# A change to a kernel

A Trainium2 kernel in Tile for eight cores. Each change is traced through the code before it is run; then its result is given, and at the end why.

## The inputs

From the reference program:

~~~python
kernel_name = 'mk_flamingo_gated_d2_seqx_r8_d9e3c0'
~~~

The reference program's inputs, by name, type and shape, before any split over the cores:

~~~text
x: bfloat16 [4, 256, 128]
ctx_1024: bfloat16 [4, 256, 128]
g_xattn: bfloat16 [2]
g_ffn: bfloat16 [2]
L0_xattn_W_q: bfloat16 [128, 128]
L0_xattn_W_k: bfloat16 [128, 128]
L0_xattn_W_v: bfloat16 [128, 128]
L0_xattn_b_v: bfloat16 [128]
L0_xattn_W_o: bfloat16 [128, 128]
L0_xattn_b_o: bfloat16 [128]
L0_ffn_A: bfloat16 [6, 100, 16]
L0_ffn_B: bfloat16 [6, 16, 128]
L0_ffn_w_gate: bfloat16 [128, 6]
L0_ffn_wt_w: bfloat16 [128, 128]
L0_ffn_wt_b: bfloat16 [128]
L0_ffn_wd_w: bfloat16 [128, 128]
L0_ffn_wd_b: bfloat16 [128]
L0_ffn_scale: bfloat16 [1]
L1_xattn_Wq: bfloat16 [128, 512]
L1_xattn_Wk: bfloat16 [128, 512]
L1_xattn_Wv: bfloat16 [128, 512]
L1_xattn_Wo: bfloat16 [512, 128]
L1_xattn_bo: bfloat16 [128]
L1_ffn_W1: bfloat16 [8, 128, 512]
L1_ffn_b1: bfloat16 [8, 512]
L1_ffn_W2: bfloat16 [8, 512, 128]
L1_ffn_b2: bfloat16 [8, 128]
L1_ffn_Wr: bfloat16 [128, 8]
L1_ffn_br: bfloat16 [8]
L1_ffn_gamma: bfloat16 [128]
L1_ffn_beta: bfloat16 [128]
~~~

## The kernel

This version passes the check below. Parts that the changes do not touch are left out, as marked.

~~~python
import numpy as np
import ml_dtypes
import concourse.tile as tile
import concourse.bass as bass
from concourse import mybir
from concourse.libnrt import (
    PhysicalAddress,
    get_dma_mask_from_physical,
    logical_to_physical_core_id,
)
F32 = mybir.dt.float32
BF16 = mybir.dt.bfloat16
U32 = mybir.dt.uint32
I32 = mybir.dt.int32
U8 = mybir.dt.uint8
ACT = mybir.ActivationFunctionType
ALU = mybir.AluOpType
AX = mybir.AxisListType
ET = mybir.EngineType
NEG = -1.0e30
LOGEPS = float(np.log(np.finfo(np.float32).eps))
EXPZERO = -87.33654
SUM_LO, SUM_HI = 1.0e-30, 1.0e30
WARM0 = 5
def input_shard_spec():
    return {
        "x": (("core_a", "core_b"), None, None),
        "ctx_1024": (("core_a", "core_b"), None, None),
    }
def _consts():
    bf = ml_dtypes.bfloat16
    m = np.full((128, 2, 256), NEG, np.float32)
    key = np.arange(128)[:, None]
    for h in range(2):
        row = 2 * np.arange(128)[None, :] + h
        for kb in range(2):
# ... lines 37 to 50 left out
def kernel(tc, ins, outs):
# ... lines 52 to 54 left out
    msk_d = nc.inline_tensor(msk_np, name="msk_tab")
    f32c_d = nc.inline_tensor(f_np, name="f32c_tab")
    sp, act, pool = nc.sync, nc.scalar, nc.gpsimd
    ve, pe = nc.vector, nc.tensor
    with (
        tc.tile_pool(name="w", bufs=1) as W,
        tc.tile_pool(name="wk", bufs=2) as K,
        tc.tile_pool(name="psS", bufs=4, space=bass.MemoryType.PSUM) as PS,
        tc.tile_pool(name="psC", bufs=2, space=bass.MemoryType.PSUM) as PC,
        tc.tile_pool(name="psP", bufs=2, space=bass.MemoryType.PSUM) as PP,
        tc.manual_schedule(engines={ET.PE, ET.Activation, ET.DVE, ET.Pool}),
    ):
        def wt(shape, dt, name):
            return W.tile(shape, dt, name=name)
        def load(name, shape, ap, eng, dt=BF16):
            t = wt(shape, dt, "t_" + name)
            eng.dma_start(out=t[:], in_=ap)
            return t
# ... lines 73 to 77 left out
        cst = wt([128, 256], BF16, "cst")
        ones = cst[:, 128:256]
        ident = cst[:, 0:128]
        pool.memset(ones, 1.0)
        pool.affine_select(ident, ones, pattern=[[1, 128]], compare_op=ALU.is_equal, fill=0.0, base=0, channel_multiplier=-1)
        xall = load("xall", [128, 2, 128], ins["x"][0].rearrange("(p s) d -> p s d", s=2), sp)
        act.preload_act_table_set("natural_log_exp_and_others")
        ctx = load("ctx", [128, 2, 128], ins["ctx_1024"][0].rearrange("(t p) d -> p t d", p=128), act)
        wk0 = load("wk0", [128, 128], ins["L0_xattn_W_k"][:, :], sp)
        fc = load("fc", [128, 24], f32c_d[:, :], sp, F32)
        wq0 = load("wq0", [128, 128], ins["L0_xattn_W_q"][:, :], sp)
        mall = load("mall", [128, 2, 256], msk_d[:, :, :], sp)
        warm_ps = PC.tile([128, 512], F32, name="warm_ps", tag="c")
        def warmup(n, cols=512):
            for _ in range(n):
                pe.matmul(warm_ps[:, 0:cols], warm[:, 0:128], warm[:, 0:cols], start=True, stop=True)
# ... lines 94 to 97 left out
        pid_pe = nc.tensor.partition_id()
        h_pe = nc.tensor.snap(pid_pe % 2)
        warmup(1, 128)
        wv0 = load("wv0", [128, 128], ins["L0_xattn_W_v"][:, :], sp)
# ... lines 102 to 104 left out
        fB = load("fB", [96, 128], ins["L0_ffn_B"].rearrange("e r c -> (e r) c"), sp)
        wdw = load("wdw", [128, 128], ins["L0_ffn_wd_w"][:, :], sp)
        wtw = load("wtw", [128, 128], ins["L0_ffn_wt_w"][:, :], sp)
        wo0 = load("wo0", [128, 128], ins["L0_xattn_W_o"][:, :], sp)
        wg = load("wg", [128, 6], ins["L0_ffn_w_gate"][:, :], sp)
        wk1 = load("wk1", [128, 512], ins["L1_xattn_Wk"][:, :], sp)
        wq1 = load("wq1", [128, 512], ins["L1_xattn_Wq"][:, :], sp)
        wv1 = load("wv1", [128, 512], ins["L1_xattn_Wv"][:, :], sp)
        wo1 = load("wo1", [128, 4, 128], ins["L1_xattn_Wo"].rearrange("(c p) d -> p c d", p=128), sp)
        w1 = load("w1", [128, 8, 512], ins["L1_ffn_W1"].rearrange("e d f -> d e f"), sp)
        w2 = load("w2", [128, 32, 128], ins["L1_ffn_W2"].rearrange("e (k p) d -> p (e k) d", p=128), sp)
        b1 = load("b1", [1, 4096], ins["L1_ffn_b1"].rearrange("e f -> (e f)").unsqueeze(0), sp)
        bdm = fc[0:96, 16:22]
        fsc = load("fsc", [128, 1], ins["L0_ffn_scale"][:].unsqueeze(0).to_broadcast([128, 1]), pool)
        bv0 = load("bv0", [128, 1], ins["L0_xattn_b_v"][:].unsqueeze(1), pool)
        bo0 = load("bo0", [1, 128], ins["L0_xattn_b_o"][:].unsqueeze(0), pool)
        wtb = load("wtb", [128, 1], ins["L0_ffn_wt_b"][:].unsqueeze(1), pool)
        wdb = load("wdb", [1, 128], ins["L0_ffn_wd_b"][:].unsqueeze(0), pool)
        V9 = wt([128, 2, 16, 9], BF16, "V9")
        pool.memset(V9[:], 1.0)
        PBt = []
        for g in range(4):
            pb = wt([128, 4, 128], BF16, f"pB{g}")
            pool.memset(pb[:, :, 0:64], 0.0)
            PBt.append(pb)
        bo1 = load("bo1", [128, 128], ins["L1_xattn_bo"][:].unsqueeze(0).to_broadcast([128, 128]), pool)
        wr = load("wr", [128, 8], ins["L1_ffn_Wr"][:, :], pool)
        br = load("br", [1, 8], ins["L1_ffn_br"][:].unsqueeze(0), pool)
        b2 = load("b2", [1, 1024], ins["L1_ffn_b2"].rearrange("e f -> (e f)").unsqueeze(0), pool)
        gam = load("gam", [128, 128], ins["L1_ffn_gamma"][:].unsqueeze(0).to_broadcast([128, 128]), pool)
        bet = load("bet", [128, 128], ins["L1_ffn_beta"][:].unsqueeze(0).to_broadcast([128, 128]), pool)
        lgs = wt([128, 8], F32, "lgs")
        pool.memset(lgs[:], -3.0e38)
        VW = wt([100, 6, 129], BF16, "VW")
        pool.memset(VW[:], 1.0)
        tg = wt([128, 4], F32, "tg")
        fs2 = wt([128, 1], F32, "fs2")
        bo0s = wt([1, 128], BF16, "bo0s")
        wdbs = wt([1, 128], BF16, "wdbs")
        VO = wt([128, 2, 8, 129], BF16, "VO")
# ... lines 145 to 152 left out
        def pool_after_tg():
            ve.tensor_tensor(fs2[:], fsc[:], tg[:, 2:3], ALU.mult)
            ve.tensor_scalar(bo0s[:], bo0[:], tg[0:1, 0:1], None, ALU.mult)
            ve.tensor_scalar(wdbs[:], wdb[:], fs2[0:1, :], None, ALU.mult)
            pool.memset(VO[:, :, :, 128:129], 1.0)
            pool.tensor_scalar(bo1s[:], bo1[:], tg[:, 1:2], None, ALU.mult)
            pool.memset(gat[:], 0.0)
        def pool_late():
            pool.memset(onef[:], 1.0)
            pool.tensor_scalar(wrf[:], wr[:], 1.0 / 256.0, None, ALU.mult)
            pool.tensor_scalar(brf[:], br[:], 0.5, None, ALU.mult)
            pool.tensor_scalar(gamf[:], gam[:], tg[:, 3:4], None, ALU.mult)
            pool.tensor_scalar(betf[:], bet[:], tg[:, 3:4], None, ALU.mult)
        def cc_ps(name, shape=(128, 512), dt=F32):
            return PC.tile(list(shape), dt, name=name, tag="c")
        def pp_ps(name, shape=(128, 512), dt=F32):
            return PP.tile(list(shape), dt, name=name, tag="p")
        def s_ps(name, shape=(128, 512)):
            return PS.tile(list(shape), F32, name=name, tag="s")
        def ln_stats(src, name, hook=None):
            st = K.tile([128, 6], F32, name="st_" + name, tag="st")
            mv = W.tile([128, 2], F32, name="mv_" + name)
            rs = W.tile([128, 1], F32, name="rs_" + name)
            ve.bn_stats(st[:], src)
            if hook:
                hook()
            ve.bn_aggr(mv[:], st[:])
            act.activation(rs[:], mv[:, 1:2], ACT.Ln, bias=eps_t, scale=1.0)
            act.activation(rs[:], rs[:], ACT.Exp, scale=-0.5)
            return mv, rs
        def layernorm(src, name, hook=None):
            mv, rs = ln_stats(src, name, hook)
            xn = K.tile([128, 128], BF16, name="xn_" + name, tag="xn")
            ve.tensor_scalar(xn[:], src, mv[:, 0:1], rs[:], ALU.subtract, ALU.mult)
            return xn, mv, rs
        def to_T(src, name):
            pt = cc_ps("pT_" + name, (128, 128), BF16)
            pe.transpose(pt[:], src, ident)
            t = W.tile([128, 128], BF16, name="T_" + name)
            ve.tensor_copy(t[:], pt[:])
            return t
# ... lines 194 to 197 left out
        okc = wt([128, 3], BF16, "okc")
        ctxT_ps = cc_ps("ctxT_ps", (128, 2, 128), BF16)
        for t in range(2):
            pe.transpose(ctxT_ps[:, t, :], ctx[:, t, :], ident)
        xsl = xall[:, bass.ds(h_ve, 1), :].rearrange("p s d -> p (s d)")
        xn1, _, _ = layernorm(xsl, "s1")
        ctxT = wt([128, 256], BF16, "ctxT")
        act.copy(ctxT[:], ctxT_ps[:].rearrange("p t k -> p (t k)"))
        xT = to_T(xn1[:], "s1")
        kT_ps = [pp_ps(f"kT_ps{i}") for i in range(2)]
        kT4 = wt([128, 4, 256], BF16, "kT4")
        pe.matmul(kT_ps[0][:, 0:256], wk0[:], ctxT[:], start=True, stop=True)
        q_ps = cc_ps("q_ps")
        pe.matmul(q_ps[:, 0:128], wq0[:], xT[:], start=True, stop=True)
        pe.matmul(kT_ps[1][:, 0:256], wk0[:], ctxT[:], start=True, stop=True)
        for v in (0, 1, 3):
            act.activation(kT4[:, v, :], kT_ps[0][:, 0:256], ACT.Copy, scale=fc[:, v:v + 1])
        qT = wt([128, 128], BF16, "qT")
        ve.tensor_copy(qT[:], q_ps[:, 0:128])
        ve.tensor_scalar(kT4[:, 2, :], kT_ps[1][:, 0:256], fc[:, 2:3], None, ALU.mult)
        mh = mall[:, bass.ds(h_pe, 1), :]
        mk0 = mh[:, :, 0:64].to_broadcast([128, 4, 64])
        mk1 = mh[:, :, 192:256].to_broadcast([128, 4, 64])
        sA = [s_ps(f"sA{g}", (128, 4, 128)) for g in range(4)]
        def maskA(g):
            pe.matmul(sA[g][:, :, 0:64], ident, mk0, start=True, stop=False, skip_group_check=True)
        maskA(0)
        act.activation(tg[:, 0:2], gx[:], ACT.Exp, scale=2.0)
        act.activation(tg[:, 2:4], gf[:], ACT.Exp, scale=2.0)
        for g in range(1, 4):
            maskA(g)
        PA = [wt([128, 4, 128], BF16, f"pA{g}") for g in range(4)]
        for v in (0, 2, 1, 3):
            for g in range(4):
                r = slice(32 * g, 32 * g + 32)
                pe.matmul(sA[g][:, v, :], kT4[r, v, 0:128], qT[r, :], start=False, stop=(v == 3), skip_group_check=True)
        for g in range(4):
            act.activation(PA[g][:], sA[g][:], ACT.Exp, scale=sc1)
        v_ps = pp_ps("v_ps")
        for kb in range(2):
            pe.matmul(v_ps[:, kb * 128:(kb + 1) * 128], ctxT[:, kb * 128:(kb + 1) * 128], wv0[:], start=True, stop=True)
        ve.tensor_copy(V9[:, :, :, 0:8], v_ps[:, 0:256].rearrange("p (k h d) -> p k h d", k=2, h=16))
        xo = wt([128, 128], BF16, "xo")
        ve.tensor_copy(xo[:], xsl)
        ve.tensor_scalar(tg[:], tg[:], 1.0, None, ALU.add)
        ve.reciprocal(tg[:], tg[:])
        ve.tensor_scalar(tg[:], tg[:], -2.0, 1.0, ALU.mult, ALU.add)
        pool_after_tg()
        aT_ps = pp_ps("aT_ps", (96, 100), BF16)
        pe.transpose(aT_ps[:], fA[:].rearrange("l e r -> l (e r)"), ident[0:100, 0:100])
        aTd = wt([96, 6, 100], BF16, "aTd")
        ve.tensor_tensor(aTd[:], aT_ps[:].unsqueeze(1).to_broadcast([96, 6, 100]), bdm.unsqueeze(2).to_broadcast([96, 6, 100]), ALU.mult)
        wdT_ps = pp_ps("wdT_ps", (128, 128), BF16)
        pe.transpose(wdT_ps[:], wdw[:], ident)
        wdTs = wt([128, 128], BF16, "wdTs")
        ve.tensor_scalar(wdTs[:], wdT_ps[:], fs2[:], None, ALU.mult)
        wo0s = wt([128, 128], BF16, "wo0s")
        ve.tensor_scalar(wo0s[:], wo0[:], tg[:, 0:1], None, ALU.mult)
        sB = []
        for gp in range(2):
            for g in (2 * gp, 2 * gp + 1):
                t = s_ps(f"sB{g}", (128, 4, 64))
                pe.matmul(t[:], ident, mk1, start=True, stop=False, skip_group_check=True)
                sB.append(t)
            for v in range(4):
                for g in (2 * gp, 2 * gp + 1):
                    r = slice(32 * g, 32 * g + 32)
                    pe.matmul(sB[g][:, v, :], kT4[r, v, 128:256], qT[r, 64:128], start=False, stop=(v == 3), skip_group_check=True)
            for g in (2 * gp, 2 * gp + 1):
                act.activation(PBt[g][:, :, 64:128], sB[g][:], ACT.Exp, scale=sc1)
        po1 = cc_ps("po")[:, 0:144].rearrange("p (h d) -> p h d", h=16)
        for h in range(16):
            pe.matmul(po1[:, h, :], PA[h // 4][:, h % 4, :], V9[:, 0, h, :], start=(h == 0), stop=False, skip_group_check=True)
        w_ps1 = s_ps("w_ps")
        pe.matmul(w_ps1[:, 0:128], ident, xo[:], start=True, stop=False)
        pe.matmul(w_ps1[:, 0:128], bv0[:].to_broadcast([128, 128]), wo0s[:], start=False, stop=False)
        pe.matmul(w_ps1[:, 0:128], ones[0:1, :], bo0s[:], start=False, stop=False)
        for h in range(16):
            pe.matmul(po1[:, h, :], PBt[h // 4][:, h % 4, :], V9[:, 1, h, :], start=False, stop=True, skip_group_check=True)
        TOK = wt([128, 6, 100], BF16, "TOK")
        ww = wt([128, 128], BF16, "ww")
        wo1s = wt([128, 4, 128], BF16, "wo1s")
        def pc_TOK():
            for hf in range(2):
                tk_ps = pp_ps(f"tk_ps{hf}")
                pe.matmul(tk_ps[:, 0:300], fB[:], aTd[:, hf * 3:hf * 3 + 3, :], start=True, stop=True)
                act.copy(TOK[:, hf * 3:hf * 3 + 3, :], tk_ps[:, 0:300].rearrange("p (e l) -> p e l", e=3))
            ww_ps = cc_ps("ww_ps")
            pe.matmul(ww_ps[:, 0:128], wtw[:], wdTs[:], start=True, stop=True)
            ve.tensor_copy(ww[:], ww_ps[:, 0:128])
        kT3 = wt([128, 4, 256], BF16, "kT3")
        vT3 = wt([128, 4, 256], BF16, "vT3")
        wqT = wt([128, 4, 128], BF16, "wqT")
        G = wt([128, 8, 256], BF16, "G")
        def pc_T(dst, wsrc, c2, nm, ev):
            k_ps = pp_ps(f"{nm}{c2}")
            for ci in range(2):
                c = 2 * c2 + ci
                pe.matmul(k_ps[:, ci * 256:(ci + 1) * 256], wsrc[:, c * 128:(c + 1) * 128], ctxT[:], start=True, stop=True)
            ev(dst[:, 2 * c2:2 * c2 + 2, :], k_ps[:].rearrange("p (c k) -> p c k", c=2))
        def pc_wqT(ev):
            wqT_ps = pp_ps("wqT_ps", (128, 4, 128), BF16)
            for c in range(4):
                pe.transpose(wqT_ps[:, c, :], wq1[:, c * 128:(c + 1) * 128], ident)
            ev(wqT[:], wqT_ps[:])
        def pc_VW(hf, ev):
            vw_ps = pp_ps(f"vw_ps{hf}", (100, 3, 128))
            for e3 in range(3):
                e = hf * 3 + e3
                pe.matmul(vw_ps[:, e3, :], TOK[:, e, :], ww[:], start=(e3 == 0), stop=False, skip_group_check=True)
                pe.matmul(vw_ps[:, e3, :], wtb[:].to_broadcast([128, 100]), wdTs[:], start=False, stop=True, skip_group_check=True)
            act.activation(VW[:, hf * 3:hf * 3 + 3, 0:128], vw_ps[:], ACT.Copy, scale=fc[0:100, 14:15])
        def pc_G(c2, par, ev, alloc=pp_ps):
            r = slice(64 * par, 64 * par + 64)
            g_ps = alloc(f"g_ps{c2}{par}")
            for ci in range(2):
                c = 2 * c2 + ci
                pe.matmul(g_ps[:, ci * 256:(ci + 1) * 256], wqT[r, c, :], kT3[r, c, :], start=True, stop=True)
            gv = G[:].rearrange("p (c t) k -> p t c k", t=2)[:, par, 2 * c2:2 * c2 + 2, :]
            ev(gv, g_ps[:].rearrange("p (c k) -> p c k", c=2))
        def pc_VO(kb, par, ev):
            r = slice(64 * par, 64 * par + 64)
            o_ps = pp_ps(f"vo_ps{kb}{par}")
            for c in range(4):
                pe.matmul(o_ps[:, c * 128:(c + 1) * 128], vT3[r, c, kb * 128:(kb + 1) * 128], wo1s[r, c, :], start=True, stop=True)
            vv = VO[:].rearrange("p b (c t) k -> p b t c k", t=2)[:, kb, par, :, 0:128]
            ev(vv, o_ps[:].rearrange("p (c k) -> p c k", c=4))
        AC, VC = act.copy, ve.tensor_copy
        def s1_tail(po, z, fill=(), w_ps=None):
            fill = list(fill) + [lambda: None] * 3
            rec = K.tile([128, 16], F32, name="rec1" + z)[:] if z else chk[:, 0:16]
            ve.reciprocal(rec, po[:, :, 8])
            at = K.tile([128, 16, 8], BF16, name="at1" + z)
            ve.tensor_tensor(at[:], po[:, :, 0:8], rec.unsqueeze(2).to_broadcast([128, 16, 8]), ALU.mult)
            if w_ps is None:
                w_ps = s_ps("w_ps" + z)
                pe.matmul(w_ps[:, 0:128], ident, xo[:], start=True, stop=False)
                pe.matmul(w_ps[:, 0:128], bv0[:].to_broadcast([128, 128]), wo0s[:], start=False, stop=False)
                pe.matmul(w_ps[:, 0:128], ones[0:1, :], bo0s[:], start=False, stop=False)
            fill[0]()
            atT = to_T(at[:].rearrange("p h d -> p (h d)"), "at1" + z)
            fill[1]()
            pe.matmul(w_ps[:, 0:128], atT[:], wo0s[:], start=False, stop=True)
            fill[2]()
            return w_ps[:, 0:128]
        x1p = s1_tail(po1, "", [
            pc_TOK,
            lambda: pc_T(kT3, wk1, 0, "k3_ps", AC),
            lambda: pc_T(kT3, wk1, 1, "k3_ps", AC),
        ], w_ps1)
        ve.tensor_scalar(wo1s[:], wo1[:], tg[:, 1:2], None, ALU.mult)
        def stage2(x1p, z):
            fast = not z
            x1 = W.tile([128, 128], F32, name="x1" + z)
            xn2, mv2, rs2 = layernorm(x1p, "s2" + z, lambda: act.copy(x1[:], x1p))
            rt = K.tile([128, 3], F32, name="rt" + z)
            pool.tensor_tensor(rt[:, 0:1], rs2[:], tg[:, 2:3], ALU.mult)
            pool.tensor_tensor(rt[:, 1:2], rt[:, 0:1], mv2[:, 0:1], ALU.mult)
            pool.tensor_scalar(rt[:, 2:3], rt[:, 0:1], 1.0, None, ALU.add)
            base1 = K.tile([128, 128], F32, name="base1" + z)
            pool.tensor_scalar(base1[:], x1[:], rt[:, 2:3], rt[:, 1:2], ALU.mult, ALU.subtract)
            if fast:
                pc_wqT(AC)
                pc_VW(0, AC)
                pc_VW(1, AC)
                pc_G(0, 0, AC, s_ps)
            x2T = to_T(xn2[:], "s2" + z)
            lg_ps = cc_ps("lg_ps" + z)
            pe.matmul(lg_ps[:, 0:6], x2T[:], wg[:], start=True, stop=True)
            ve.tensor_copy(lgs[:, 0:6], lg_ps[:, 0:6])
            mx8 = K.tile([128, 8], F32, name="mx8" + z)
            ix8 = K.tile([128, 8], U32, name="ix8" + z)
            ve.max(mx8[:], lgs[:])
            ve.max_index(ix8[:], mx8[:], lgs[:])
            ixf = K.tile([128, 1], F32, name="ixf" + z)
            ve.tensor_copy(ixf[:], ix8[:, 0:1])
            mkE = K.tile([128, 6], BF16, name="mkE" + z)
            ve.tensor_scalar(mkE[:], fc[:, 8:14], ixf[:], NEG, ALU.not_equal, ALU.mult)
            PT2 = K.tile([100, 6, 128], BF16, name="PT2" + z)
            s2h = []
            if fast:
                for hf in range(2):
                    s2 = s_ps(f"s2_{hf}", (100, 3, 128))
                    for e3 in range(3):
                        pe.matmul(s2[:, e3, :], TOK[:, hf * 3 + e3, :], x2T[:], start=(e3 == 0), stop=False, skip_group_check=True)
                    s2h.append(s2)
            dx_ps = cc_ps("dx_ps" + z)
            pe.matmul(dx_ps[:, 0:128], ones[0:1, :], wdbs[:], start=True, stop=False)
            pe.matmul(dx_ps[:, 0:128], x2T[:], wdTs[:], start=False, stop=True)
            if fast:
                pc_G(0, 1, AC)
                for hf in range(2):
                    s2 = s2h[hf]
                    for e3 in range(3):
                        e = hf * 3 + e3
                        pe.matmul(s2[:, e3, :], mkE[:, e:e + 1].to_broadcast([128, 100]), ident, start=False, stop=(e3 == 2), skip_group_check=True)
                    act.activation(PT2[:, hf * 3:hf * 3 + 3, :], s2[:], ACT.Exp, bias=fc[0:100, 6:7], scale=sc2)
                base2 = K.tile([128, 128], F32, name="base2")
                ve.tensor_tensor(base2[:], dx_ps[:, 0:128], base1[:], ALU.add)
                pc_G(1, 0, VC)
                pc_T(vT3, wv1, 0, "v3_ps", AC)
            else:
                m2 = K.tile([128, 3], F32, name="m2" + z)
                for hf in range(2):
                    s2 = s_ps(f"s2_{hf}" + z)[:, 0:300].rearrange("p (e l) -> p e l", e=3)
                    pe.matmul(s2, x2T[:], TOK[:, hf * 3:hf * 3 + 3, :], start=True, stop=False)
                    pe.matmul(s2, ident, mkE[:, hf * 3:hf * 3 + 3].unsqueeze(2).to_broadcast([128, 3, 100]), start=False, stop=True)
                    ve.tensor_reduce(m2[:, hf:hf + 1], s2, op=ALU.max, axis=AX.XY)
                    s2h.append(s2)
                ve.tensor_tensor(m2[:, 2:3], m2[:, 0:1], m2[:, 1:2], ALU.max)
                ve.tensor_scalar(m2[:, 2:3], m2[:, 2:3], -sc2, None, ALU.mult)
                P2 = K.tile([128, 6, 100], BF16, name="P2" + z)
                for hf in range(2):
                    act.activation(P2[:, hf * 3:hf * 3 + 3, :], s2h[hf], ACT.Exp, bias=m2[:, 2:3], scale=sc2)
                for hf in range(2):
                    tp = pp_ps(f"tp2_{hf}" + z, (128, 3, 128), BF16)
                    for e3 in range(3):
                        pe.transpose(tp[0:100, e3, :], P2[:, hf * 3 + e3, :], ident)
                    ve.tensor_copy(PT2[:, hf * 3:hf * 3 + 3, :], tp[0:100, :, :])
# ... lines 417 to 419 left out
            rec2 = K.tile([128, 1], F32, name="rec2" + z)[:] if z else chk[:, 16:17]
            ve.reciprocal(rec2, d_ps[:, 128:129])
            x2 = W.tile([128, 128], F32, name="x2" + z)
            if fast:
                ve.scalar_tensor_tensor(x2[:], d_ps[:, 0:128], rec2, base2[:], ALU.mult, ALU.add)
                dd = K.tile([128, 128], F32, name="dd")
                pool.tensor_tensor(dd[:], x2[:], base1[:], ALU.subtract)
                lim = K.tile([128, 2], F32, name="lim")
# ... lines 428 to 431 left out
            else:
                dx = K.tile([128, 128], F32, name="dx" + z)
                ve.tensor_copy(dx[:], dx_ps[:, 0:128])
                dd = K.tile([128, 128], F32, name="dd" + z)
                ve.scalar_tensor_tensor(dd[:], d_ps[:, 0:128], rec2, dx[:], ALU.mult, ALU.add)
                lim = K.tile([128, 3], F32, name="lim" + z)
# ... lines 438 to 441 left out
                gm = K.tile([128, 128], U8, name="gm" + z)
                ve.tensor_scalar(gm[:], dd[:], lim[:, 0:1], lim[:, 1:2], ALU.mult, ALU.is_lt)
                le = K.tile([128, 128], F32, name="le" + z)
# ... lines 445 to 447 left out
                ve.tensor_tensor(x2[:], dd[:], base1[:], ALU.add)
            return x2
        chkd = []
        x2 = stage2(x1p, "")
        pool_late()
        def stage3(x2, z):
            fast = not z
            acc = [K.tile([128, 128], F32, name=f"acc{i}" + z) for i in range(2)]
            pool.tensor_tensor(acc[0][:], x2[:], bo1s[:], ALU.add)
            if fast:
                pc_T(vT3, wv1, 1, "v3_ps", AC)
                pc_G(1, 1, AC)
                pc_VO(0, 0, AC)
            xn3, _, _ = layernorm(x2[:], "s3" + z)
            if fast:
                pc_VO(1, 0, VC)
                pc_VO(0, 1, AC)
                pc_VO(1, 1, AC)
            x3T = to_T(xn3[:], "s3" + z)
            P3 = []
            if fast:
                def scores3(hp):
                    s3 = s_ps(f"s3_{hp}", (128, 2, 2, 128))
                    for hi in range(2):
                        for kb in range(2):
                            pe.matmul(s3[:, hi, kb, :], G[:, 2 * hp + hi, kb * 128:(kb + 1) * 128], x3T[:], start=True, stop=True)
                    p3 = K.tile([128, 2, 2, 128], BF16, name=f"p3_{hp}", tag=f"p3_{hp}")
                    act.activation(p3[:], s3[:], ACT.Exp, scale=sc3)
                    P3.append(p3)
                dd, lim = chkd[0]
                ddo = K.tile([128, 128], BF16, name="ddo")
# ... lines 479 to 482 left out
            x3 = W.tile([128, 128], F32, name="x3" + z)
            for hp in range(4):
# ... lines 485 to 487 left out
                else:
                    p3 = K.tile([128, 2, 2, 128], BF16, name=f"p3_{hp}" + z, tag="p3" + z)
                    rec3 = K.tile([128, 2], F32, name=f"rec3_{hp}" + z, tag="rec3" + z)[:]
# ... lines 491 to 493 left out
                    m3 = K.tile([128, 2], F32, name=f"m3_{hp}" + z, tag="m3" + z)
                    ve.tensor_reduce(m3[:], s3[:], op=ALU.max, axis=AX.X)
                    ve.tensor_scalar(m3[:], m3[:], -sc3, None, ALU.mult)
                    pq = K.tile([128, 2, 256], BF16, name=f"pq3_{hp}" + z, tag="pq3" + z)
# ... lines 498 to 529 left out
        okt = K.tile([128, 25], BF16, name="okt")
        okt2 = K.tile([128, 25], BF16, name="okt2")
        def stage4a(x3, z):
# ... lines 533 to 546 left out
            su = K.tile([128, 1], F32, name="su" + z)
# ... lines 548 to 557 left out
        with tc.collective(replica_groups=groups, shared_outs=[every[:], gat[:]], sems=2) as cc:
            flag = nc.values_load(fli[0:1, 0:1], min_val=0, max_val=1)
            with tc.If(flag == 1):
# ... lines 561 to 564 left out
                mq = K.tile([128, 256], F32, name="mq" + z)
                ve.tensor_copy(mq[:], s1[:, 0:256])
                po_sb = K.tile([128, 16, 9], F32, name="po_sb" + z)
                with tc.For_i(0, 4, 1) as v:
                    kv = K.tile([128, 256], BF16, name="kv" + z)
                    ve.tensor_copy(kv[:], kT4[:, bass.ds(v, 1), :].rearrange("p o k -> p (o k)"))
                    vv = K.tile([128, 2, 4, 9], BF16, name="vv" + z)
                    for kb in range(2):
                        ve.tensor_copy(vv[:, kb], V9[:, kb].rearrange("p (g v) d -> p v g d", g=4)[:, bass.ds(v, 1), :, :].rearrange("p o g d -> p (o g) d"))
                    po_ps = cc_ps("po" + z)[:, 0:36].rearrange("p (g d) -> p g d", g=4)
                    for g in range(4):
# ... lines 576 to 578 left out
                        sm = K.tile([128, 256], F32, name=f"sm1_{g}" + z, tag="sm1" + z)
                        ve.tensor_tensor(sm[:], mq[:], s1b[:, 0:256], ALU.add)
                        m1 = K.tile([128, 1], F32, name=f"m1_{g}" + z, tag="m1" + z)
                        ve.tensor_reduce(m1[:], sm[:], op=ALU.max, axis=AX.X)
                        ve.tensor_scalar(m1[:], m1[:], -sc1, None, ALU.mult)
                        pq = K.tile([128, 256], BF16, name=f"pq1_{g}" + z, tag="pq1" + z)
# ... lines 585 to 588 left out
                        pt1 = K.tile([128, 2, 128], BF16, name=f"pt1_{g}" + z, tag="pt1" + z)
# ... lines 590 to 602 left out
            lg4 = K.tile([1, 8], F32, name="lg4")
            ve.tensor_tensor(lg4[:], ev[:, 0, 0, :], ev[:, 0, 1, :], ALU.add)
            m4 = K.tile([1, 8], F32, name="m4")
            i4 = K.tile([1, 8], U32, name="i4")
# ... lines 607 to 613 left out
            for k in range(2):
# ... lines 615 to 621 left out
                hT.append(K.tile([128, 4, 128], BF16, name=f"hT{k}"))
            z4 = K.tile([1, 8], F32, name="z4")
            ve.tensor_scalar(z4[:], m4[:], m4[:, 0:1], None, ALU.subtract)
            th = K.tile([1, 8], F32, name="th")
            act.activation(th[:], z4[:], ACT.Tanh, scale=0.5)
            dn = K.tile([1, 8], F32, name="dn")
            ve.tensor_scalar(dn[:], th[:], -1.0, 1.0, ALU.mult, ALU.add)
            ve.reciprocal(dn[:], dn[:])
            ex = K.tile([1, 8], F32, name="ex")
            zs = K.tile([1, 1], F32, name="zs")
            ve.scalar_tensor_tensor(ex[:], th[:], 1.0, dn[:], ALU.add, ALU.mult, accum_out=zs[:])
            ve.reciprocal(zs[:], zs[:])
            pd = K.tile([1, 1], F32, name="pd")
            ve.tensor_scalar(pd[:], ex[:, 0:1], ex[:, 1:2], zs[:], ALU.subtract, ALU.mult)
            act.activation(hT[0][:], hs[0][:], ACT.Gelu)
            th2 = K.tile([1, 1], F32, name="th2")
            act.activation(th2[:], pd[:], ACT.Tanh, scale=0.5)
            ge = act.activation(hT[1][:], hs[1][:], ACT.Gelu)
            cw = K.tile([1, 2], F32, name="cw")
# ... lines 641 to 644 left out
            cwb = K.tile([128, 2], F32, name="cwb")
            ve.tensor_copy(cwb[:], cw_ps[:, 0:2])
            y = None
            for k in range(2):
# ... lines 649 to 653 left out
                yk = K.tile([128, 128], F32, name=f"y{k}")
# ... lines 655 to 658 left out
            yg = K.tile([128, 128], F32, name="yg")
# ... lines 660 to 676 left out
        gv = gat[:].rearrange("p b s d -> p b (s d)")
        sp.dma_start(out=ov[:, 0:2, :], in_=gv[:, 0:2, :])
        act.dma_start(out=ov[:, 2:4, :], in_=gv[:, 2:4, :])
~~~

## The check

Each version is built for the chip and then run in the instruction-level simulator with its race detector on. The run must end, and the outputs must be finite and agree with the reference within bounds. A version can fail by a data race, a semaphore race, a deadlock, NaN or inf, wrong values, a read of memory that it has not written, or a refusal by the build. The simulator fills memory that was never written with NaN and refuses most reads of bytes that still belong to an earlier tile. Tile gives a tile its slot at its first write; tiles of one tag take their slots in the order in which the code first writes them, while other ready work may be reordered; a deadlock over slots is found when the kernel is built.

## Change 1, to the kernel above

~~~diff
--- before.py
+++ after.py
@@ -80,13 +80,15 @@
         ident = cst[:, 0:128]
         pool.memset(ones, 1.0)
         pool.affine_select(ident, ones, pattern=[[1, 128]], compare_op=ALU.is_equal, fill=0.0, base=0, channel_multiplier=-1)
+        negid = wt([128, 128], BF16, "negid")
+        ve.tensor_scalar(negid[:], ident, NEG, None, ALU.mult)
         xall = load("xall", [128, 2, 128], ins["x"][0].rearrange("(p s) d -> p s d", s=2), sp)
         act.preload_act_table_set("natural_log_exp_and_others")
         ctx = load("ctx", [128, 2, 128], ins["ctx_1024"][0].rearrange("(t p) d -> p t d", p=128), act)
         wk0 = load("wk0", [128, 128], ins["L0_xattn_W_k"][:, :], sp)
+        mall = load("mall", [128, 2, 256], msk_d[:, :, :], sp)
+        wq0 = load("wq0", [128, 128], ins["L0_xattn_W_q"][:, :], sp)
         fc = load("fc", [128, 24], f32c_d[:, :], sp, F32)
-        wq0 = load("wq0", [128, 128], ins["L0_xattn_W_q"][:, :], sp)
-        mall = load("mall", [128, 2, 256], msk_d[:, :, :], sp)
         warm_ps = PC.tile([128, 512], F32, name="warm_ps", tag="c")
         def warmup(n, cols=512):
             for _ in range(n):
@@ -120,6 +122,7 @@
         bo0 = load("bo0", [1, 128], ins["L0_xattn_b_o"][:].unsqueeze(0), pool)
         wtb = load("wtb", [128, 1], ins["L0_ffn_wt_b"][:].unsqueeze(1), pool)
         wdb = load("wdb", [1, 128], ins["L0_ffn_wd_b"][:].unsqueeze(0), pool)
+        iot = wt([128, 6], U32, "iot")
         V9 = wt([128, 2, 16, 9], BF16, "V9")
         pool.memset(V9[:], 1.0)
         PBt = []
@@ -151,6 +154,7 @@
         brf = wt([1, 8], F32, "brf")
         onef = wt([1, 128], F32, "onef")
         def pool_after_tg():
+            pool.tensor_copy(iot[:], fc[:, 8:14])
             ve.tensor_tensor(fs2[:], fsc[:], tg[:, 2:3], ALU.mult)
             ve.tensor_scalar(bo0s[:], bo0[:], tg[0:1, 0:1], None, ALU.mult)
             ve.tensor_scalar(wdbs[:], wdb[:], fs2[0:1, :], None, ALU.mult)
@@ -174,11 +178,11 @@
             mv = W.tile([128, 2], F32, name="mv_" + name)
             rs = W.tile([128, 1], F32, name="rs_" + name)
             ve.bn_stats(st[:], src)
-            if hook:
-                hook()
             ve.bn_aggr(mv[:], st[:])
             act.activation(rs[:], mv[:, 1:2], ACT.Ln, bias=eps_t, scale=1.0)
             act.activation(rs[:], rs[:], ACT.Exp, scale=-0.5)
+            if hook:
+                hook()
             return mv, rs
         def layernorm(src, name, hook=None):
             mv, rs = ln_stats(src, name, hook)
@@ -204,9 +208,16 @@
         ctxT = wt([128, 256], BF16, "ctxT")
         act.copy(ctxT[:], ctxT_ps[:].rearrange("p t k -> p (t k)"))
         xT = to_T(xn1[:], "s1")
+        mh = mall[:, bass.ds(h_pe, 1), :]
+        mk0 = mh[:, :, 0:64].to_broadcast([128, 4, 64])
+        mk1 = mh[:, :, 192:256].to_broadcast([128, 4, 64])
+        sA = [s_ps(f"sA{g}", (128, 4, 128)) for g in range(4)]
+        def maskA(g):
+            pe.matmul(sA[g][:, :, 0:64], ident, mk0, start=True, stop=False, skip_group_check=True)
         kT_ps = [pp_ps(f"kT_ps{i}") for i in range(2)]
         kT4 = wt([128, 4, 256], BF16, "kT4")
         pe.matmul(kT_ps[0][:, 0:256], wk0[:], ctxT[:], start=True, stop=True)
+        maskA(0)
         q_ps = cc_ps("q_ps")
         pe.matmul(q_ps[:, 0:128], wq0[:], xT[:], start=True, stop=True)
         pe.matmul(kT_ps[1][:, 0:256], wk0[:], ctxT[:], start=True, stop=True)
@@ -215,13 +226,6 @@
         qT = wt([128, 128], BF16, "qT")
         ve.tensor_copy(qT[:], q_ps[:, 0:128])
         ve.tensor_scalar(kT4[:, 2, :], kT_ps[1][:, 0:256], fc[:, 2:3], None, ALU.mult)
-        mh = mall[:, bass.ds(h_pe, 1), :]
-        mk0 = mh[:, :, 0:64].to_broadcast([128, 4, 64])
-        mk1 = mh[:, :, 192:256].to_broadcast([128, 4, 64])
-        sA = [s_ps(f"sA{g}", (128, 4, 128)) for g in range(4)]
-        def maskA(g):
-            pe.matmul(sA[g][:, :, 0:64], ident, mk0, start=True, stop=False, skip_group_check=True)
-        maskA(0)
         act.activation(tg[:, 0:2], gx[:], ACT.Exp, scale=2.0)
         act.activation(tg[:, 2:4], gf[:], ACT.Exp, scale=2.0)
         for g in range(1, 4):
@@ -246,15 +250,73 @@
         aT_ps = pp_ps("aT_ps", (96, 100), BF16)
         pe.transpose(aT_ps[:], fA[:].rearrange("l e r -> l (e r)"), ident[0:100, 0:100])
         aTd = wt([96, 6, 100], BF16, "aTd")
-        ve.tensor_tensor(aTd[:], aT_ps[:].unsqueeze(1).to_broadcast([96, 6, 100]), bdm.unsqueeze(2).to_broadcast([96, 6, 100]), ALU.mult)
-        wdT_ps = pp_ps("wdT_ps", (128, 128), BF16)
+        wdT_ps = cc_ps("wdT_ps", (128, 128), BF16)
         pe.transpose(wdT_ps[:], wdw[:], ident)
         wdTs = wt([128, 128], BF16, "wdTs")
         ve.tensor_scalar(wdTs[:], wdT_ps[:], fs2[:], None, ALU.mult)
         wo0s = wt([128, 128], BF16, "wo0s")
         ve.tensor_scalar(wo0s[:], wo0[:], tg[:, 0:1], None, ALU.mult)
+        ve.tensor_tensor(aTd[:], aT_ps[:].unsqueeze(1).to_broadcast([96, 6, 100]), bdm.unsqueeze(2).to_broadcast([96, 6, 100]), ALU.mult)
+        kT3 = wt([128, 4, 256], BF16, "kT3")
+        vT3 = wt([128, 4, 256], BF16, "vT3")
+        wqT = wt([128, 4, 128], BF16, "wqT")
+        G = wt([128, 8, 256], BF16, "G")
+        TOK = wt([128, 6, 100], BF16, "TOK")
+        ww = wt([128, 128], BF16, "ww")
+        wo1s = wt([128, 4, 128], BF16, "wo1s")
+        AC, VC = act.copy, ve.tensor_copy
+        def mm_T(wsrc, c2, nm):
+            k_ps = pp_ps(f"{nm}{c2}")
+            for ci in range(2):
+                c = 2 * c2 + ci
+                pe.matmul(k_ps[:, ci * 256:(ci + 1) * 256], wsrc[:, c * 128:(c + 1) * 128], ctxT[:], start=True, stop=True)
+            return k_ps
+        def ev_T(dst, c2, k_ps, ev):
+            ev(dst[:, 2 * c2:2 * c2 + 2, :], k_ps[:].rearrange("p (c k) -> p c k", c=2))
+        def pc_T(dst, wsrc, c2, nm, ev):
+            ev_T(dst, c2, mm_T(wsrc, c2, nm), ev)
+        def pc_wqT(ev):
+            wqT_ps = cc_ps("wqT_ps", (128, 4, 128), BF16)
+            for c in range(4):
+                pe.transpose(wqT_ps[:, c, :], wq1[:, c * 128:(c + 1) * 128], ident)
+            ev(wqT[:], wqT_ps[:])
+        def mm_TOK(hf):
+            tk_ps = s_ps(f"tk_ps{hf}")
+            pe.matmul(tk_ps[:, 0:300], fB[:], aTd[:, hf * 3:hf * 3 + 3, :], start=True, stop=True)
+            return tk_ps
+        def ev_TOK(hf, tk_ps):
+            act.copy(TOK[:, hf * 3:hf * 3 + 3, :], tk_ps[:, 0:300].rearrange("p (e l) -> p e l", e=3))
+        def mm_VW(hf, alloc):
+            vw_ps = alloc(f"vw_ps{hf}", (100, 3, 128))
+            for e3 in range(3):
+                e = hf * 3 + e3
+                pe.matmul(vw_ps[:, e3, :], TOK[:, e, :], ww[:], start=(e3 == 0), stop=False, skip_group_check=True)
+                pe.matmul(vw_ps[:, e3, :], wtb[:].to_broadcast([128, 100]), wdTs[:], start=False, stop=True, skip_group_check=True)
+            return vw_ps
+        def ev_VW(hf, vw_ps):
+            act.activation(VW[:, hf * 3:hf * 3 + 3, 0:128], vw_ps[:], ACT.Copy, scale=fc[0:100, 14:15])
+        def mm_G(c, alloc=pp_ps):
+            g_ps = alloc(f"g_ps{c}")
+            for par in range(2):
+                r = slice(64 * par, 64 * par + 64)
+                pe.matmul(g_ps[:, par * 256:(par + 1) * 256], wqT[r, c, :], kT3[r, c, :], start=True, stop=True)
+            return g_ps
+        def ev_G(c, g_ps, ev):
+            ev(G[:, 2 * c:2 * c + 2, :], g_ps[:].rearrange("p (t k) -> p t k", t=2))
+        def mm_VO(c, alloc=pp_ps):
+            o_ps = alloc(f"vo_ps{c}")
+            for kb in range(2):
+                for par in range(2):
+                    r = slice(64 * par, 64 * par + 64)
+                    q = kb * 2 + par
+                    pe.matmul(o_ps[:, q * 128:(q + 1) * 128], vT3[r, c, kb * 128:(kb + 1) * 128], wo1s[r, c, :], start=True, stop=True)
+            return o_ps
+        def ev_VO(c, o_ps, ev):
+            ev(VO[:, :, 2 * c:2 * c + 2, 0:128], o_ps[:].rearrange("p (b t k) -> p b t k", b=2, t=2))
         sB = []
         for gp in range(2):
+            if gp == 1:
+                pc_T(kT3, wk1, 0, "k3_ps", VC)
             for g in (2 * gp, 2 * gp + 1):
                 t = s_ps(f"sB{g}", (128, 4, 64))
                 pe.matmul(t[:], ident, mk1, start=True, stop=False, skip_group_check=True)
@@ -265,103 +327,60 @@
                     pe.matmul(sB[g][:, v, :], kT4[r, v, 128:256], qT[r, 64:128], start=False, stop=(v == 3), skip_group_check=True)
             for g in (2 * gp, 2 * gp + 1):
                 act.activation(PBt[g][:, :, 64:128], sB[g][:], ACT.Exp, scale=sc1)
+        pc_T(kT3, wk1, 1, "k3_ps", VC)
         po1 = cc_ps("po")[:, 0:144].rearrange("p (h d) -> p h d", h=16)
         for h in range(16):
             pe.matmul(po1[:, h, :], PA[h // 4][:, h % 4, :], V9[:, 0, h, :], start=(h == 0), stop=False, skip_group_check=True)
         w_ps1 = s_ps("w_ps")
-        pe.matmul(w_ps1[:, 0:128], ident, xo[:], start=True, stop=False)
-        pe.matmul(w_ps1[:, 0:128], bv0[:].to_broadcast([128, 128]), wo0s[:], start=False, stop=False)
-        pe.matmul(w_ps1[:, 0:128], ones[0:1, :], bo0s[:], start=False, stop=False)
+        tk0 = mm_TOK(0)
+        ev_TOK(0, tk0)
         for h in range(16):
             pe.matmul(po1[:, h, :], PBt[h // 4][:, h % 4, :], V9[:, 1, h, :], start=False, stop=True, skip_group_check=True)
-        TOK = wt([128, 6, 100], BF16, "TOK")
-        ww = wt([128, 128], BF16, "ww")
-        wo1s = wt([128, 4, 128], BF16, "wo1s")
-        def pc_TOK():
-            for hf in range(2):
-                tk_ps = pp_ps(f"tk_ps{hf}")
-                pe.matmul(tk_ps[:, 0:300], fB[:], aTd[:, hf * 3:hf * 3 + 3, :], start=True, stop=True)
-                act.copy(TOK[:, hf * 3:hf * 3 + 3, :], tk_ps[:, 0:300].rearrange("p (e l) -> p e l", e=3))
-            ww_ps = cc_ps("ww_ps")
-            pe.matmul(ww_ps[:, 0:128], wtw[:], wdTs[:], start=True, stop=True)
-            ve.tensor_copy(ww[:], ww_ps[:, 0:128])
-        kT3 = wt([128, 4, 256], BF16, "kT3")
-        vT3 = wt([128, 4, 256], BF16, "vT3")
-        wqT = wt([128, 4, 128], BF16, "wqT")
-        G = wt([128, 8, 256], BF16, "G")
-        def pc_T(dst, wsrc, c2, nm, ev):
-            k_ps = pp_ps(f"{nm}{c2}")
-            for ci in range(2):
-                c = 2 * c2 + ci
-                pe.matmul(k_ps[:, ci * 256:(ci + 1) * 256], wsrc[:, c * 128:(c + 1) * 128], ctxT[:], start=True, stop=True)
-            ev(dst[:, 2 * c2:2 * c2 + 2, :], k_ps[:].rearrange("p (c k) -> p c k", c=2))
-        def pc_wqT(ev):
-            wqT_ps = pp_ps("wqT_ps", (128, 4, 128), BF16)
-            for c in range(4):
-                pe.transpose(wqT_ps[:, c, :], wq1[:, c * 128:(c + 1) * 128], ident)
-            ev(wqT[:], wqT_ps[:])
-        def pc_VW(hf, ev):
-            vw_ps = pp_ps(f"vw_ps{hf}", (100, 3, 128))
-            for e3 in range(3):
-                e = hf * 3 + e3
-                pe.matmul(vw_ps[:, e3, :], TOK[:, e, :], ww[:], start=(e3 == 0), stop=False, skip_group_check=True)
-                pe.matmul(vw_ps[:, e3, :], wtb[:].to_broadcast([128, 100]), wdTs[:], start=False, stop=True, skip_group_check=True)
-            act.activation(VW[:, hf * 3:hf * 3 + 3, 0:128], vw_ps[:], ACT.Copy, scale=fc[0:100, 14:15])
-        def pc_G(c2, par, ev, alloc=pp_ps):
-            r = slice(64 * par, 64 * par + 64)
-            g_ps = alloc(f"g_ps{c2}{par}")
-            for ci in range(2):
-                c = 2 * c2 + ci
-                pe.matmul(g_ps[:, ci * 256:(ci + 1) * 256], wqT[r, c, :], kT3[r, c, :], start=True, stop=True)
-            gv = G[:].rearrange("p (c t) k -> p t c k", t=2)[:, par, 2 * c2:2 * c2 + 2, :]
-            ev(gv, g_ps[:].rearrange("p (c k) -> p c k", c=2))
-        def pc_VO(kb, par, ev):
-            r = slice(64 * par, 64 * par + 64)
-            o_ps = pp_ps(f"vo_ps{kb}{par}")
-            for c in range(4):
-                pe.matmul(o_ps[:, c * 128:(c + 1) * 128], vT3[r, c, kb * 128:(kb + 1) * 128], wo1s[r, c, :], start=True, stop=True)
-            vv = VO[:].rearrange("p b (c t) k -> p b t c k", t=2)[:, kb, par, :, 0:128]
-            ev(vv, o_ps[:].rearrange("p (c k) -> p c k", c=4))
-        AC, VC = act.copy, ve.tensor_copy
-        def s1_tail(po, z, fill=(), w_ps=None):
-            fill = list(fill) + [lambda: None] * 3
+        tk1 = mm_TOK(1)
+        ev_TOK(1, tk1)
+        def s1_tail(po, z):
+            fast = not z
             rec = K.tile([128, 16], F32, name="rec1" + z)[:] if z else chk[:, 0:16]
             ve.reciprocal(rec, po[:, :, 8])
             at = K.tile([128, 16, 8], BF16, name="at1" + z)
             ve.tensor_tensor(at[:], po[:, :, 0:8], rec.unsqueeze(2).to_broadcast([128, 16, 8]), ALU.mult)
-            if w_ps is None:
-                w_ps = s_ps("w_ps" + z)
-                pe.matmul(w_ps[:, 0:128], ident, xo[:], start=True, stop=False)
-                pe.matmul(w_ps[:, 0:128], bv0[:].to_broadcast([128, 128]), wo0s[:], start=False, stop=False)
-                pe.matmul(w_ps[:, 0:128], ones[0:1, :], bo0s[:], start=False, stop=False)
-            fill[0]()
+            w_ps = w_ps1 if fast else s_ps("w_ps" + z)
+            pe.matmul(w_ps[:, 0:128], ident, xo[:], start=True, stop=False)
+            pe.matmul(w_ps[:, 0:128], bv0[:].to_broadcast([128, 128]), wo0s[:], start=False, stop=False)
+            pe.matmul(w_ps[:, 0:128], ones[0:1, :], bo0s[:], start=False, stop=False)
+            if fast:
+                ww_ps = pp_ps("ww_ps")
+                pe.matmul(ww_ps[:, 0:128], wtw[:], wdTs[:], start=True, stop=True)
+                ve.tensor_copy(ww[:], ww_ps[:, 0:128])
+                pc_wqT(AC)
             atT = to_T(at[:].rearrange("p h d -> p (h d)"), "at1" + z)
-            fill[1]()
+            if fast:
+                ve.tensor_scalar(wo1s[:], wo1[:], tg[:, 1:2], None, ALU.mult)
+                v3 = mm_T(wv1, 0, "v3_ps")
             pe.matmul(w_ps[:, 0:128], atT[:], wo0s[:], start=False, stop=True)
-            fill[2]()
+            if fast:
+                vws = [mm_VW(0, s_ps), mm_VW(1, pp_ps)]
+                gs0 = [v3, vws]
+                return w_ps[:, 0:128], gs0
             return w_ps[:, 0:128]
-        x1p = s1_tail(po1, "", [
-            pc_TOK,
-            lambda: pc_T(kT3, wk1, 0, "k3_ps", AC),
-            lambda: pc_T(kT3, wk1, 1, "k3_ps", AC),
-        ], w_ps1)
-        ve.tensor_scalar(wo1s[:], wo1[:], tg[:, 1:2], None, ALU.mult)
+        x1p, (v3p, vws) = s1_tail(po1, "")
         def stage2(x1p, z):
             fast = not z
             x1 = W.tile([128, 128], F32, name="x1" + z)
-            xn2, mv2, rs2 = layernorm(x1p, "s2" + z, lambda: act.copy(x1[:], x1p))
+            xn2, mv2, rs2 = layernorm(x1p, "s2" + z, (lambda: ev_T(vT3, 0, v3p, VC)) if fast else None)
             rt = K.tile([128, 3], F32, name="rt" + z)
             pool.tensor_tensor(rt[:, 0:1], rs2[:], tg[:, 2:3], ALU.mult)
-            pool.tensor_tensor(rt[:, 1:2], rt[:, 0:1], mv2[:, 0:1], ALU.mult)
+            pool.tensor_scalar(rt[:, 1:2], mv2[:, 0:1], rt[:, 0:1], -1.0, ALU.mult, ALU.mult)
             pool.tensor_scalar(rt[:, 2:3], rt[:, 0:1], 1.0, None, ALU.add)
+            if fast:
+                ev_VW(0, vws[0])
+                g0 = mm_G(0)
             base1 = K.tile([128, 128], F32, name="base1" + z)
-            pool.tensor_scalar(base1[:], x1[:], rt[:, 2:3], rt[:, 1:2], ALU.mult, ALU.subtract)
-            if fast:
-                pc_wqT(AC)
-                pc_VW(0, AC)
-                pc_VW(1, AC)
-                pc_G(0, 0, AC, s_ps)
+            act.activation(base1[:], x1p, ACT.Identity, bias=rt[:, 1:2], scale=rt[:, 2:3])
             x2T = to_T(xn2[:], "s2" + z)
+            if fast:
+                ev_VW(1, vws[1])
+                ev_G(0, g0, AC)
             lg_ps = cc_ps("lg_ps" + z)
             pe.matmul(lg_ps[:, 0:6], x2T[:], wg[:], start=True, stop=True)
             ve.tensor_copy(lgs[:, 0:6], lg_ps[:, 0:6])
@@ -369,10 +388,8 @@
             ix8 = K.tile([128, 8], U32, name="ix8" + z)
             ve.max(mx8[:], lgs[:])
             ve.max_index(ix8[:], mx8[:], lgs[:])
-            ixf = K.tile([128, 1], F32, name="ixf" + z)
-            ve.tensor_copy(ixf[:], ix8[:, 0:1])
             mkE = K.tile([128, 6], BF16, name="mkE" + z)
-            ve.tensor_scalar(mkE[:], fc[:, 8:14], ixf[:], NEG, ALU.not_equal, ALU.mult)
+            ve.tensor_tensor(mkE[:], iot[:], ix8[:, 0:1].to_broadcast([128, 6]), ALU.not_equal)
             PT2 = K.tile([100, 6, 128], BF16, name="PT2" + z)
             s2h = []
             if fast:
@@ -385,23 +402,25 @@
             pe.matmul(dx_ps[:, 0:128], ones[0:1, :], wdbs[:], start=True, stop=False)
             pe.matmul(dx_ps[:, 0:128], x2T[:], wdTs[:], start=False, stop=True)
             if fast:
-                pc_G(0, 1, AC)
+                g1 = mm_G(1, s_ps)
                 for hf in range(2):
                     s2 = s2h[hf]
                     for e3 in range(3):
                         e = hf * 3 + e3
-                        pe.matmul(s2[:, e3, :], mkE[:, e:e + 1].to_broadcast([128, 100]), ident, start=False, stop=(e3 == 2), skip_group_check=True)
+                        pe.matmul(s2[:, e3, :], mkE[:, e:e + 1].to_broadcast([128, 100]), negid[:], start=False, stop=(e3 == 2), skip_group_check=True)
                     act.activation(PT2[:, hf * 3:hf * 3 + 3, :], s2[:], ACT.Exp, bias=fc[0:100, 6:7], scale=sc2)
                 base2 = K.tile([128, 128], F32, name="base2")
                 ve.tensor_tensor(base2[:], dx_ps[:, 0:128], base1[:], ALU.add)
-                pc_G(1, 0, VC)
-                pc_T(vT3, wv1, 0, "v3_ps", AC)
+                ev_G(1, g1, VC)
+                pc_T(vT3, wv1, 1, "v3_ps", VC)
+                g2 = mm_G(2)
+                ev_G(2, g2, AC)
             else:
                 m2 = K.tile([128, 3], F32, name="m2" + z)
                 for hf in range(2):
                     s2 = s_ps(f"s2_{hf}" + z)[:, 0:300].rearrange("p (e l) -> p e l", e=3)
                     pe.matmul(s2, x2T[:], TOK[:, hf * 3:hf * 3 + 3, :], start=True, stop=False)
-                    pe.matmul(s2, ident, mkE[:, hf * 3:hf * 3 + 3].unsqueeze(2).to_broadcast([128, 3, 100]), start=False, stop=True)
+                    pe.matmul(s2, negid[:], mkE[:, hf * 3:hf * 3 + 3].unsqueeze(2).to_broadcast([128, 3, 100]), start=False, stop=True)
                     ve.tensor_reduce(m2[:, hf:hf + 1], s2, op=ALU.max, axis=AX.XY)
                     s2h.append(s2)
                 ve.tensor_tensor(m2[:, 2:3], m2[:, 0:1], m2[:, 1:2], ALU.max)
@@ -455,15 +474,21 @@
             acc = [K.tile([128, 128], F32, name=f"acc{i}" + z) for i in range(2)]
             pool.tensor_tensor(acc[0][:], x2[:], bo1s[:], ALU.add)
             if fast:
-                pc_T(vT3, wv1, 1, "v3_ps", AC)
-                pc_G(1, 1, AC)
-                pc_VO(0, 0, AC)
-            xn3, _, _ = layernorm(x2[:], "s3" + z)
-            if fast:
-                pc_VO(1, 0, VC)
-                pc_VO(0, 1, AC)
-                pc_VO(1, 1, AC)
+                vo0 = mm_VO(0)
+                g3 = mm_G(3)
+                ev_VO(0, vo0, AC)
+                vo1 = mm_VO(1)
+                def hook():
+                    ev_VO(1, vo1, VC)
+                    ev_G(3, g3, AC)
+            xn3, _, _ = layernorm(x2[:], "s3" + z, hook if fast else None)
+            if fast:
+                vo2 = mm_VO(2)
+                ev_VO(2, vo2, AC)
             x3T = to_T(xn3[:], "s3" + z)
+            if fast:
+                vo3 = mm_VO(3)
+                ev_VO(3, vo3, VC)
             P3 = []
             if fast:
                 def scores3(hp):
~~~

### Trace

1. Diff, in order.
- `negid` (SBUF, 128x128 BF16) is made by DVE from `ident`; the loads of `mall`, `wq0` and `fc` swap places on sp.
- `iot` (U32, 128x6) is filled by Pool in `pool_after_tg`.
- In `ln_stats` the hook runs after `bn_aggr` and the two ACT steps.
- `mh`, `mk0`, `mk1`, `sA` and `maskA(0)` move ahead of `q_ps`.
- `wdT_ps` and `wqT_ps` move from tag p to tag c; `tk_ps` moves from p to s; `ww_ps` moves from c to p.
- `pc_T`, `pc_VW`, `pc_G` and `pc_VO` split into mm and ev halves. G and VO are now grouped by c instead of by par.
- `w_ps1` is first written in `s1_tail`.
- `base1` moves from Pool to ACT and reads PSUM `x1p`; the copy into `x1` goes.
- `mkE` becomes 0/1, multiplied by `negid`.
- Stage 3 issues VO(0..3) and G(3) around the layernorm.

2. `negid`: does DVE read `ident` before Pool fills it? `pool.affine_select(ident, ...)` precedes it in the code, so Tile orders the read. The values are 0 or NEG, finite in BF16. The new SBUF use is small, 256 bytes for `negid` and 24 for `iot`.

3. `iot`: `pool.tensor_copy(iot[:], fc[:, 8:14])` is SBUF to SBUF, legal on Pool. The old code compared `fc[:, 8:14]` with the converted index; `_consts` is partly left out, but equality with an index needs whole numbers there, so conversion to U32 keeps them. `ve.tensor_tensor(mkE, iot, ix8..., not_equal)` then gives 0 or 1. In the fast path out[l,t] = mkE[t,e]*NEG, from `negid` as moving operand. In the slow path `negid` is stationary and gives NEG*mkE. Both match the old mask.

4. `base1`: old value x1*rt2 - rt1, with rt1 = rt0*mean. New rt1 is mean*rt0*(-1), and `act.activation(base1[:], x1p, ACT.Identity, bias=rt[:, 1:2], scale=rt[:, 2:3])` adds it. The value is the same. ACT may read PSUM; DVE reads of the same tile are ordered against it by Tile's bank tracking. `x1` is no longer written, and no printed line reads it; part of stage2 is left out.

5. Tag s (4 slots), by first write: sA0..3, sB0..3, tk0, tk1, w_ps, vw_ps0, s2_0, s2_1, g1, d_ps, s3_0. `w_ps1` is named before tk0, but takes its slot only in `s1_tail`. tk0 and tk1 are evacuated by `ev_TOK` on ACT, which frees slots for s2_0 and s2_1. w_ps is last read by `base1`, before g1. vw_ps0 is freed by `ev_VW(0, vws[0])`. No later instruction is needed for an earlier slot here, so this ring closes.

6. Tag p (2 slots): kT0, kT1, v_ps, aT, k3_0, k3_1, ww, v3_0, vw1, g0. Could g0 wait for ever? v3 and vw1 hold both slots when `mm_G(0)` reaches PE. The hook `ev_T(vT3, 0, v3p, VC)` is traced inside the earlier layernorm and needs only v3 and DVE's place after `bn_aggr`; it does not need g0. The slot comes free.

7. Tag p later: v3_1, g2, vo0, g3, vo1, vo2, vo3. vo1 takes vo0's slot after `ev_VO(0, vo0, AC)`; vo2 follows the hook's evacuations of vo1 and g3; vo3 waits for an earlier evacuation. ACT runs evac vo0, Ln, Exp, evac g3, evac vo2, and none of them waits on a later PE step. No cycle.

8. Tag c (2 slots), from pT_s1 to dx: pT_s1, q, wdT, po, wqT, pT_at1, pT_s2, lg, dx. This closes for the printed part.

9. Layouts. `ev_G` writes `G[:, 2c:2c+2]` with t = par, the old (c t) order. `ev_VO` writes with q = kb*2+par viewed as (b t k), the right order too. Sources: `wo1s` is written on DVE before the first VO; chunks 2 and 3 of `vT3` are written by `pc_T(vT3, wv1, 1, ...)` before VO(2). All are written in time.

10. Which row tiles write one bank? Old `pc_G` fixed `par` for a whole tile: both ci matmuls used rows 64*par..64*par+63, and the other par had its own PSUM tile. Old `pc_VO` likewise ran four c with one par. The new `mm_G` runs, for c = 0: par 0, lhsT `wqT[0:64, 0, :]`, rhs `kT3[0:64, 0, :]`, into `g_ps[:, 0:256]`; then par 1, rows 64..127, into `g_ps[:, 256:512]`. Columns 0..511 of F32 are exactly one 2048-byte bank, all 128 partitions, so the same four quadrants.

11. Can the two overlap? K is 64 and the start partitions are 0 and 64, so they are distinct row tiles. The Trainium skill's TensorE page says matmuls in distinct row groups run concurrently, a few ns apart. Its PSUM page says different row tiles may not access one bank at the same time, that software must keep them apart, and that such writes into one bank x quadrant raise a collision. Disjoint columns do not help, as the conflict is by bank and quadrant.

12. Does Tile order them? Both are TensorE writes to one tile; for two TensorE instructions it gives queue order only, which is stated not to be enough across row tiles. Nothing is issued between par 0 and par 1 in `mm_G`: neither a full-height matmul nor a semaphore. Question: do the stationary loads separate them? The TensorE page lets LDWEIGHTS for another row group be pulled ahead, so they do not.

13. `mm_VO` repeats it: for c = 0 the q sequence 0,1,2,3 alternates rows 0..63 and 64..127 in one `o_ps` bank. The stage-1 loops are different: `sA[g]` and `sB[g]` keep one 32-row tile per PSUM tile, and the mask into the same bank uses all 128 rows, so its row groups overlap those that follow.

14. Slots, values and first writes hold. The first fault is expected at `mm_G(0)` in stage 2, where two row tiles write one PSUM bank with nothing ordering them; `mm_VO` would follow with the same. The forecast is a PSUM bank conflict, reported as a race. The remaining doubt is whether the detector models row-tile concurrency.

Verdict before the run: it fails with a data race (chance of passing: 27 in 100).

### Result

The version failed with a data race.

~~~text
concourse.bass_interp.WorkerRaceCondition: Worker process crashed during simulation: 1 (exit code 1), 2 (exit code 1), 3 (exit code 1), 4 (exit code 1), 5 (exit code 1), 6 (exit code 1), 7 (exit code 1), 8 (exit code 1)
Worker 1 raised bass_rust.PsumBankConflict: PSUM bank conflict (core 0): PE WRITE(g_ps0_456) and the earlier PE WRITE(g_ps0_456) both use PSUM bank 6, partitions 0-31, and nothing orders them: the earlier instruction is PE instruction #238 and engine PE is only synchronized with PE instructions through #212. PSUM collision: two Tensor Engine matmuls from different row tiles (stationary operands at SBUF partitions 0 and 64, tiling mode 64x128) write the same PSUM bank quadrant (partitions 0-127 and 0-127) without ordering. The PE array runs different row tiles of one tiling mode concurrently; o [cut]
Prior Instruction I-457 :  PE Matmult wait:S[DVE_88]>=30 out=[dt.float32@g_ps0_456_set:[[512, 128], [1, 256]]] in=[dt.bfloat16@kT3_319_set:[[1024, 64], [1, 256]], dt.bfloat16@wqT_321_set:[[512, 64], [1, 128]]] start_tensor_calc=True stop_tensor_calc=True tile_size=(64, 128) tile_position=(0, 0) ldweights=False  layer=timed_kernel
Current Instruction I-458 :  PE Matmult out=[dt.float32@g_ps0_456_set+256:[[512, 128], [1, 256]]] in=[dt.bfloat16@kT3_319_set+65536:[[1024, 64], [1, 256]], dt.bfloat16@wqT_321_set+32768:[[512, 64], [1, 128]]] start_tensor_calc=True stop_tensor_calc=True tile_size=(64, 128) tile_position=(64, 0) ldweights=False  update:S[PE_88]+=2 layer=timed_kernel
Prior Instruction Traceback:
File "kernel.py", line 470, in kernel
x2 = stage2(x1p, "")
File "kernel.py", line 377, in stage2
g0 = mm_G(0)
File "kernel.py", line 302, in mm_G
pe.matmul(g_ps[:, par * 256:(par + 1) * 256], wqT[r, c, :], kT3[r, c, :], start=True, stop=True)
~~~

## Trying a fix

Steps 10 to 12 hold: I-457 (tile_position (0, 0)) and I-458 ((64, 0)) are the par 0 and par 1 matmuls of `mm_G(0)`, both in bank 6. Step 13's `mm_VO` repeats the slip. Each PSUM tile needs one `par`; the message's end is cut.

~~~diff
--- before.py
+++ after.py
@@ -296,22 +296,27 @@
         def ev_VW(hf, vw_ps):
             act.activation(VW[:, hf * 3:hf * 3 + 3, 0:128], vw_ps[:], ACT.Copy, scale=fc[0:100, 14:15])
-        def mm_G(c, alloc=pp_ps):
-            g_ps = alloc(f"g_ps{c}")
-            for par in range(2):
-                r = slice(64 * par, 64 * par + 64)
-                pe.matmul(g_ps[:, par * 256:(par + 1) * 256], wqT[r, c, :], kT3[r, c, :], start=True, stop=True)
+        def mm_G(i, alloc=pp_ps):
+            c2, par = i // 2, i % 2
+            r = slice(64 * par, 64 * par + 64)
+            g_ps = alloc(f"g_ps{i}")
+            for ci in range(2):
+                c = 2 * c2 + ci
+                pe.matmul(g_ps[:, ci * 256:(ci + 1) * 256], wqT[r, c, :], kT3[r, c, :], start=True, stop=True)
             return g_ps
-        def ev_G(c, g_ps, ev):
-            ev(G[:, 2 * c:2 * c + 2, :], g_ps[:].rearrange("p (t k) -> p t k", t=2))
-        def mm_VO(c, alloc=pp_ps):
-            o_ps = alloc(f"vo_ps{c}")
-            for kb in range(2):
-                for par in range(2):
-                    r = slice(64 * par, 64 * par + 64)
-                    q = kb * 2 + par
-                    pe.matmul(o_ps[:, q * 128:(q + 1) * 128], vT3[r, c, kb * 128:(kb + 1) * 128], wo1s[r, c, :], start=True, stop=True)
+        def ev_G(i, g_ps, ev):
+            c2, par = i // 2, i % 2
+            gv = G[:].rearrange("p (c t) k -> p t c k", t=2)[:, par, 2 * c2:2 * c2 + 2, :]
+            ev(gv, g_ps[:].rearrange("p (c k) -> p c k", c=2))
+        def mm_VO(i, alloc=pp_ps):
+            par, kb = i // 2, i % 2
+            r = slice(64 * par, 64 * par + 64)
+            o_ps = alloc(f"vo_ps{i}")
+            for c in range(4):
+                pe.matmul(o_ps[:, c * 128:(c + 1) * 128], vT3[r, c, kb * 128:(kb + 1) * 128], wo1s[r, c, :], start=True, stop=True)
             return o_ps
-        def ev_VO(c, o_ps, ev):
-            ev(VO[:, :, 2 * c:2 * c + 2, 0:128], o_ps[:].rearrange("p (b t k) -> p b t k", b=2, t=2))
+        def ev_VO(i, o_ps, ev):
+            par, kb = i // 2, i % 2
+            vv = VO[:].rearrange("p b (c t) k -> p b t c k", t=2)[:, kb, par, :, 0:128]
+            ev(vv, o_ps[:].rearrange("p (c k) -> p c k", c=4))
         sB = []
         for gp in range(2):
~~~

Each G and VO tile now has one 64-row tile, and slot reuse waits for an evacuation. Calls, tile counts and slot order stay the same. VO(0) now needs all four chunks of `vT3`; both copies precede it in stage 2. G(0) needs `kT3` chunks 0 and 1, also written. Four tiles each still cover every output block. The remaining risk is a fault that the early stop hid, such as the `iot` comparison or the slow path. Chance of passing: 87 in 100.

The patched version passed the check.

The run confirms that the patched version passes the check; it was not run on a chip. The patch cures the fault, since each G and VO tile is written from a single 64-row tile. It gives up the grouping by c: G(0) now also needs chunk 1 of `kT3`, and VO(0) needs all four of `vT3`. The `mm_VO` hunk was not tested alone.

## Why change 1 failed

The deciding rule stands in both the message and the Trainium skill's PSUM page: different row tiles of one tiling mode may not write one bank quadrant unordered. The kernel before the change used the same half-height operands, but `pc_G` and `pc_VO` fixed `par` for each PSUM tile.

A chip would meet the same fault (not run): that page measured error 1004 for such writes at four or more fp32 columns, and those of `mm_G` have 256.

The trace in hindsight. The forecast of the failure was right, and steps 10 to 12 decided it.

Step 1 is false in "the loads of `mall`, `wq0` and `fc` swap places": the order goes from `fc`, `wq0`, `mall` to `mall`, `wq0`, `fc`, so `wq0` stays between and only two are exchanged. Nothing rests on it.

The same slip in `mm_VO`, from step 13, was not reached; the patched version has it removed. Step 3 leaned on the left-out `_consts`. The result settles step 14's doubt: the detector does model row tiles.

To carry over. When matmuls with less than full contraction height are regrouped into other PSUM tiles, list the operands' start partitions per bank: two different row tiles of one tiling mode writing one bank quadrant need ordering beyond the TensorE queue, even at disjoint columns.
